# A change to a kernel

A Trainium2 kernel in raw Bass. Each change is traced through the code before it is run; then its result is given, and at the end why.

## The inputs

The reference program's inputs, by name, type and shape:

~~~text
x: float32 [8, 256, 512]
ctx_2048: float32 [8, 256, 512]
L0_xattn_Wq: float32 [512, 512]
L0_xattn_Wk: float32 [128, 512]
L0_xattn_Wv: float32 [128, 512]
L0_xattn_Wfc: float32 [512, 512]
L0_xattn_bfc: float32 [512]
L0_ffn_gate_weight: float32 [8, 512]
L0_ffn_gate_w: float32 [8, 352, 512]
L0_ffn_up_w: float32 [8, 352, 512]
L0_ffn_down_w: float32 [8, 512, 352]
L0_ffn_sh_gate_w: float32 [704, 512]
L0_ffn_sh_up_w: float32 [704, 512]
L0_ffn_sh_down_w: float32 [512, 704]
~~~

## The kernel

This version passes the check below. Parts that the changes do not touch are left out, as marked.

~~~python
from contextlib import ExitStack
import concourse.bass as bass
from concourse import mybir
F32 = mybir.dt.float32
BF16 = mybir.dt.bfloat16
I32 = mybir.dt.int32
F16 = mybir.dt.float16
ALU = mybir.AluOpType
ACT = mybir.ActivationFunctionType
AX = mybir.AxisListType
P = 128
D = 512
KD = D // P
BATCH, SEQ = 8, 256
T = BATCH * SEQ
TILES = T // P
# ... lines 17 to 20 left out
NE, F = 8, 352
SH = 2
FT = [(0, 128), (128, 128), (256, 96)]
# ... lines 24 to 28 left out
NF = len(FT)
FP = NF * P
DN_W = NF * D
ROOT_BITS = float(0x5F3759DF + (15 << 23))
SLOTS = 2 * T // P + NE - 1
BLOCKS, BT = 4, 512
# ... lines 35 to 40 left out
SIDES, SIDE = 2, P // 2
MG, HH, UB = 2, 2, BT // SEQ
# ... lines 43 to 45 left out
XT_BANKS = (6, 7, 1, 2)
Q_BANKS = ((1, 2, 3, 4),) * 3 + ((2, 3, 4, 2),)
# ... lines 48 to 51 left out
VW = 32
# ... lines 53 to 55 left out
EARLY = TILES // 2
CUT_W = 8
PA, PB, PC = SH * EARLY, SLOTS, SH * (TILES - EARLY)
def build(nc, x, ctxT, wqT, wkvT, wfcT, bfc, gwT, wgu, wdn, out):
# ... lines 60 to 74 left out
    with ExitStack() as ctx:
# ... lines 76 to 79 left out
        psum = ctx.enter_context(nc.psum_tensor("psum", [P, 8 * 512], F32))
        bank = [psum[:, i * 512:(i + 1) * 512] for i in range(8)]
# ... lines 82 to 94 left out
        def ring_turn(i):
            return RING[:i].count(RING[i])
# ... lines 97 to 186 left out
        y_scale = stats[:, 0, 0:4]
# ... lines 188 to 224 left out
        gather_1, gather_2, res_out = [[words((TILES * j + q) * D, D) for q in range(TILES)] for j in range(3)]
        res_out[0:3] = [zero_row[:], ln16_sb[:], dn_tail[:]]
# ... lines 227 to 229 left out
        h16 = [h[:].bitcast(F16).rearrange("p (s f) -> p s f", s=2) for h in h_sb]
# ... lines 231 to 233 left out
        hT = [sb(f"hT{i}", [P, 2, NF, P], F16) for i in range(2)]
        route = sb("route", [P, 3, TILES, NE])
        logits, score, pos = route[:, 0], route[:, 1], route[:, 2]
        ident16 = tri[:].bitcast(F16)[:, 0:P]
# ... lines 238 to 249 left out
        w1 = sb("w1", [P, TILES])
        w2 = sb("w2", [P, TILES])
# ... lines 252 to 270 left out
        y_factor, h_high, h_cut = sem("y_factor"), sem("h_high"), sem("h_cut")
        hT_ld = [sem(f"hT_ld{s}") for s in range(2)]
        consts = sem("consts")
        step = sem("step")
# ... lines 275 to 318 left out
        x2_ld, sx_ld, MAX_SEEN = max_ld[0:2], max_ld[2:4], 16 * CUTS // 4
        SX_SEEN = MAX_SEEN + 16 * EARLY // 2
        base_st = [sem(f"base_st{s}") for s in range(2)]
        g_ready, u_ready, sil_done = sem("g_ready"), sem("u_ready"), sem("sil_done")
        dn_done, y_evac = sem("dn_done"), sem("y_evac")
        slot_ld = [sem(f"slot_ld{s}") for s in range(2)]
        xt_ready, xt_evac = sem("xt_ready"), sem("xt_evac")
        y_st = [sem(f"y_st{s}") for s in range(2)]
        lx_ld, LX_SEEN = c_ld, (16, 32)
        cx2_ld, CX2_SEEN = c_first, 32
        gat_ld = [sem(f"gat_ld{q}") for q in range(4)]
        out_done = sem("out_done")
        out_st, OUT_SEEN = x_ld + [w_q], (32, 16, 16, 0)
        B0, C0 = PA, PA + PB
        GU_BANKS = [(0, 1), (2, 3)]
        Y_BANKS = [4, 5]
# ... lines 335 to 344 stand in the diff
        @block.sync
        def _(sp):
            def load_ctx(n):
                s = n % 2
                if n >= 2:
                    sp.wait_ge(v_ready, n - 1)
                if n == 0:
                    for k in range(KD):
                        sp.dma_start(wkv_sb[:, k, :], wkvT[:, k, :]).then_inc(c_first[k], 16)
                        sp.dma_start(cxT[s][:, k, :], ctxT[n, :, k, :]).then_inc(c_first[k], 16)
                else:
                    sp.dma_start(cxT[s], ctxT[n]).then_inc(c_ld[s], 16)
            def load_x_block(n):
                if n >= 3:
                    sp.wait_ge(xT_ready, TPB * (n - 2))
# ... lines 360 to 386 left out
            def load_down(e):
                if e < NE - 1:
                    sp.dma_start(dn_raw(e + 1), wdn[e]).then_inc(dn_ld_late if e in (5, 6) else dn_ld, 16)
                else:
                    for j, to in enumerate((zero_row, ln16_sb, dn_tail)):
                        sp.dma_start(to[:], wdn[e, :, j * D:(j + 1) * D]).then_inc(dn_ld_last, 16)
            def load_unit(n, m, sides=range(SIDES)):
                for side in sides:
                    for i in range(len(PARTS_Q)):
                        at = SIDE * side + HD * i
                        sp.dma_start(
                            q_st[m][at:at + HD].rearrange("d g h t -> d (g h t)"),
                            q_parts[PARTS_Q[i], m, bass.ds(n, 1)]
                            .rearrange("o (d a x) t -> (o a) d (x t)", d=HD, a=SIDES)[side]).then_inc(st_ld[m], 16)
# ... lines 401 to 447 left out
            for u in range(12, 16):
                if u + 2 < UNITS:
                    nm_rows(u + 2)
                for i in {12: (0, 1, 2), 13: (3, 4)}.get(u, ()):
# ... lines 452 to 510 left out
            def h_rows(w):
                s = w % 2
                sp.wait_ge(h_cut, w + 1)
                if w >= 2:
                    sp.wait_ge(dn_done, w - 1)
                sp.dma_start(hT[s][:].rearrange("p a j t -> p (a j) t"), h_sb[s][:].bitcast(F16),
                             transpose=True).then_inc(hT_ld[s], 16)
# ... lines 518 to 528 left out
            def store_base(t, s):
                sp.wait_ge(y_evac, 2 * t + 2)
# ... lines 531 to 533 left out
            for w in range(B0):
                t, c = w // 2, w % 2
                if c == 1 and 2 <= t < EARLY - 2:
# ... lines 537 to 549 left out
                    sp.wait_ge(fc_ready, TILES)
                    sp.wait_ge(xb_done, TILES)
                if w == 6:
                    sp.wait_ge(u_ready, 4)
                if 1 <= w < 8:
                    load_down(w - 1)
                if w == 2 * (EARLY - 3) + 1:
                    sp.wait_ge(table_ready, 1)
                    load_down(NE - 1)
                if w >= 5 and c == 1 and t < EARLY:
                    sp.wait_ge(base_st[t % 2], 16 * ((t - 2) // 2 + 1))
                    load_res_x2(t, t % 2)
            def load_late(m, s):
                sp.dma_start(late_xT[s], tile_of(xnT_dram, m + EARLY)).then_inc(lx_ld[s], 16)
            def store_slots(n, s):
                sp.wait_ge(y_evac, B0 + 1 + n)
# ... lines 566 to 573 stand in the diff
                sp.wait_ge(u_ready, B0 + m - 1)
                sp.dma_start(xT[s].rearrange("p (k t) -> p k t", t=P), x16[s], transpose=True).then_inc(sx_ld[s], 16)
            def load_pair(m, side):
                if m < EARLY:
                    load_res(m + side * EARLY, 2 * m + side)
            for w in range(B0, C0):
                if w == B0:
                    store_base(EARLY - 2, 0)
                h_rows(w)
                if w == B0 + 1:
                    store_base(EARLY - 1, 1)
                if w >= B0 + 2:
                    store_slots(w - B0 - 2, w % 2)
                m = w - B0 + 3
                if FIRST_ROWS <= m < SLOTS:
                    slot_rows(m, m % 2)
                if w == C0 - 8:
                    sp.wait_ge(dn_cut, SH + NE)
                    for s in range(2):
                        sp.wait_ge(base_st[s], 16 * EARLY // 2)
                    load_pair(0, 0)
                if w == C0 - 7:
                    load_pair(0, 1)
                if w == C0 - 6:
                    load_pair(1, 0)
                if m == SLOTS + 1:
# ... lines 600 to 633 stand in the diff
                sp.wait_ge(out_st[q], OUT_SEEN[q] + 16 * EARLY // 2)
        @block.gpsimd
        def _(pool):
            def select(out_, pattern, op, base_, mult_):
                nc.gpsimd.affine_select(out=out_, in_=out_, compare_op=op, fill=0.0, base=base_,
                                        pattern=pattern, channel_multiplier=mult_).then_inc(pstep, 1)
            for s in range(2):
                nc.gpsimd.memset(h_sb[s][:], 0.0)
            nc.gpsimd.memset(zero_row[:], 0.0).then_inc(consts, 1)
            nc.gpsimd.memset(ident[:], 1.0)
            nc.gpsimd.memset(tri[:], 1.0)
            nc.gpsimd.memset(lower[:], 1.0)
            nc.gpsimd.memset(ones[:], 1.0).then_inc(pstep, 1)
            pool.wait_ge(pstep, 1)
            select(ident[:], [[-1, P]], ALU.is_equal, 0, 1)
            select(tri[:], [[1, P]], ALU.is_gt, 0, -1)
# ... lines 650 to 660 left out
            for s in range(4):
                for side in range(SIDES):
                    nc.gpsimd.memset(k_st[s][SIDE * side + SIDE // 2:SIDE * (side + 1)], ONE).then_inc(kones, 1)
# ... lines 664 to 709 left out
            def add_bias(i):
                pool.wait_ge(xb_ld[i % 2], i // 2 * 16 + 16)
                nc.gpsimd.tensor_tensor(xb_sb[i % 2], xb_sb[i % 2], bfc_sb, ALU.add).then_inc(xb_done, 1)
# ... lines 713 to 724 left out
            def dn_second(e, count, pieces):
                pool.wait_ge(dn_high, count)
                n = DN_W // len(pieces)
                for j, raw in enumerate(pieces):
                    scaled = nc.gpsimd.tensor_tensor(raw, raw, dn_scale[:, e:e + 1].broadcast_to([P, n]), ALU.mult)
                scaled.then_inc(dn_scaled, 1)
                pool.wait_ge(dn_scaled, count)
                for j, raw in enumerate(pieces):
# ... lines 733 to 751 left out
            nc.gpsimd.iota(lane_iota, [[1, P]], base=0, channel_multiplier=0,
                           allow_small_or_imprecise_dtypes=True).then_inc(iotas, 1)
            nc.gpsimd.iota(tok_id, [[P, TILES]], base=0, channel_multiplier=1,
                           allow_small_or_imprecise_dtypes=True).then_inc(iotas, 1)
            def gather_slot(m):
                if m >= 2:
                    pool.wait_ge(xt_ready, m - 1)
                nc.gpsimd.indirect_dma_start(
                    out=slot_in[m % 2], out_offset=None, in_=xn2_rows,
                    in_offset=bass.IndirectOffsetOnAxis(ap=slot_tok[:, m:m + 1], axis=0)).then_inc(slot_ld[m % 2], 16)
            pool.wait_ge(toks_done, 1)
            for s in range(2):
                pool.wait_ge(xn2_stored[s], FREE + 16 * TILES // 2)
            for m in range(SLOTS):
                gather_slot(m)
            for s in range(2):
# ... lines 768 to 774 stand in the diff
                for to, idx in ((gather_1[q], p1_i), (gather_2[q], p2_i)):
                    nc.gpsimd.indirect_dma_start(
                        out=to, out_offset=None, in_=slot_y,
                        in_offset=bass.IndirectOffsetOnAxis(ap=idx[:, t:t + 1], axis=0)).then_inc(gat_ld[q % 4], 16)
        @block.scalar
        def _(act):
            act.dma_start(x_in[0], x_blocks[0]).then_inc(x_ld[0], 16)
            for stored in parts_st + lnt_stored:
                act.sem_inc(stored, FREE)
            act.wait_ge(consts, 2)
            def cut_first(n, l):
                par, uses = (KQ * n + l) % 3, (KQ * n + l) // 3
                act.wait_ge(kq_ready, KQ * n + l + 1)
                if l == 0:
                    act.wait_ge(kq_scaled, n + 2)
                act.wait_ge(parts_st[par], FREE + 16 * uses)
# ... lines 791 to 809 left out
            def wq_first(m):
                cols = slice(m * P, (m + 1) * P)
# ... lines 812 to 905 left out
            def dn_first(e, pieces):
                for j, raw in enumerate(pieces):
# ... lines 908 to 929 left out
            def silu(w, par, n, inv):
                act.wait_ge(g_ready, w + 1)
                if not (isinstance(w, int) and w < 2):
                    act.wait_ge(hT_ld[par], n * 16)
                nc.scalar.activation(silu_out[par], two_parts(bank[GU_BANKS[par][0]]), ACT.Silu, scale=inv).then_inc(sil_done, 1)
            def square(w, par):
                act.wait_ge(h_raw, w + 1)
                nc.scalar.activation(bank[GU_BANKS[par][0]][:, 0:F], bank[GU_BANKS[par][1]][:, 0:F], ACT.Square,
                                     accum_out=h_sum[:, par:par + 1]).then_inc(h_square, 1)
            def hidden_high(w, par):
                act.wait_ge(h_factor, w + 1)
                nc.scalar.activation(h16[par][:, 0, 0:F], bank[GU_BANKS[par][1]][:, 0:F], ACT.Copy,
# ... lines 942 to 952 left out
            def unit(w, par, n, inv, between=None):
                silu(w, par, n, inv)
                if between is not None:
# ... lines 956 to 960 left out
            silu(0, 0, 0, shared_inv(0))
# ... lines 962 to 965 left out
            silu(1, 1, 0, shared_inv(1))
# ... lines 967 to 971 left out
            assert TOTAL % 2 == 1 and B0 % 2 == 0 and C0 % 2 == 1
            for w in range(2, B0):
                unit(w, w % 2, w // 2, shared_inv(w % 2), None if w < CUT_W else lambda: cut_down(w - CUT_W))
            def routed_unit(j, par, n):
                unit(j + B0, par, n, inv_now[:, par, 0:1])
            def x_high(m, s, n, seen):
                act.wait_ge(slot_ld[s], n * 16 + 16)
                if seen is not None:
# ... lines 980 to 982 left out
            for j in range(1, 3):
                routed_unit(j, j % 2, (B0 + j) // 2)
                m = j + 3
                act.wait_ge(base_st[m % 2], 16 * EARLY // 2)
# ... lines 987 to 996 left out
            with act.Fori(C0 // 2, (TOTAL - 1) // 2) as i:
                for par in range(2):
                    unit(i * 2 + (par + 1), 1 - par, i + par, shared_inv(par))
            act.wait_ge(dn_done, TOTAL - 2)
            act.wait_ge(xt_ready, SLOTS + 1)
            nc.scalar.copy(hT[0][:, 0, :, :], last_hT[0]).then_inc(h_high, 1)
        @block.tensor
        def _(pe):
            def project_k(n):
# ... lines 1006 to 1008 left out
                for k in range(KD):
                    if n == 0:
                        pe.wait_ge(c_first[k], 32)
                    mm = nc.tensor.matmul(bank[0], wkv_sb[:, k, 0:P], cxT[n % 2][:, k, :], start=(k == 0), stop=(k == KD - 1))
                mm.then_inc(kq_ready, 1)
            def project_v(n, a):
                for k in range(KD):
                    mm = nc.tensor.matmul(bank[5][:, a * P:(a + 1) * P], cxT[n % 2][:, k, a * P:(a + 1) * P],
                                          wkv_sb[:, k, P:2 * P], start=(k == 0), stop=(k == KD - 1))
                if a == TPB - 1:
                    mm.then_inc(v_ready, 1)
            def project_q(n, m, between=None):
# ... lines 1021 to 1030 left out
                for k in range(KD):
                    for i, (xp, wp) in enumerate(((0, 0), (0, 1), (1, 0))):
                        mm = nc.tensor.matmul(bank[Q_BANKS[n][m]], wq16[:, wp, k, m * P:(m + 1) * P], xnT[n % 2][:, xp, k, :],
                                              start=(k == 0 and i == 0), stop=(k == KD - 1 and i == 2))
                    if k == KD - 1:
                        mm.then_inc(kq_ready, 1)
                    if between is not None and k % 2 == 1:
# ... lines 1038 to 1043 left out
            def max_fill(v, s, j, qt, banks=(0, 2)):
# ... lines 1045 to 1048 left out
                for side in reversed(range(SIDES)):
                    for h in range(HH):
                        lo, hi = SIDE * side, SIDE * side + STACK
                        mm = nc.tensor.matmul(bank[banks[qt] + side][:, h * SEQ:(h + 1) * SEQ],
# ... lines 1053 to 1055 left out
                mm.then_inc(max_ready, 1)
            def unit_ready(v, s, n):
                pe.wait_ge(st_ld[s], (n + 1) * (16 * 2 * SIDES * len(PARTS_Q)))
            def max_transpose(v, par, to):
                pe.wait_ge(max_done, v * (2 * UG) + 2 * UG)
                nc.tensor.transpose(bank[to][0:NM, MXT:MXT + P], mx[par], ident[:]).then_inc(mxt_ready, 1)
            def x_transpose(n, a):
# ... lines 1063 to 1068 left out
                for k in range(KD):
                    tr = nc.tensor.transpose(bank[XT_BANKS[a]][:, k * P:(k + 1) * P],
                                             x_in[n % 3][:, a, k * P:(k + 1) * P], ident[:])
                tr.then_inc(xT_ready, 1)
            for n in range(BLOCKS):
                last = n == BLOCKS - 1
# ... lines 1075 to 1088 left out
                else:
                    if last:
                        pe.wait_ge(rest_done, n * KQ + 4)
                        max_transpose(0, 0, to=3)
# ... lines 1093 to 1111 left out
            def score_fill(G, f):
                u, j = G // UG, G % UG
                s, g, b, kt, side = u % 4, j // UB, j % UB, f // 2, f % 2
                if G * FILLS + f >= 2:
                    pe.wait_ge(exp_done, G * FILLS + f - 1)
                lo, hi = SIDE * side, SIDE * side + ROWS
                nc.tensor.matmul(bank[4 + side].rearrange("p (h t) -> p h t", h=HH),
# ... lines 1119 to 1121 left out
            def pv_part(G, kt):
# ... lines 1123 to 1128 left out
                for c in range(HPG):
                    mm = nc.tensor.matmul(bank[6][VW * c:VW * (c + 1), 0:SEQ], v_now,
                                          probs[G % 2][:, kt, c * SEQ:(c + 1) * SEQ],
                                          start=(kt == 0), stop=(kt == 1), tile_position=(0, VW * c))
                if kt == 1:
                    mm.then_inc(pv_ready, 1)
            def pair_transpose(G):
# ... lines 1136 to 1142 left out
                for b in range(UB):
                    for qt in range(2):
                        tr = nc.tensor.transpose(bank[7][:, (2 * b + qt) * P:(2 * b + qt + 1) * P],
                                                 o_raw[(G + b) % 4][:, qt * P:(qt + 1) * P], ident[:])
                tr.then_inc(ot_ready, 1)
# ... lines 1148 to 1192 left out
            def ot_transpose(t, r, n):
# ... lines 1194 to 1197 left out
                for k in range(KD):
                    tr = nc.tensor.transpose(bank[s][:, k * P:(k + 1) * P], a_in[r][:, k * P:(k + 1) * P], ident[:])
                tr.then_inc(ota_ready, 1)
            def out_project(t, s):
# ... lines 1202 to 1204 left out
                for k in range(KD):
                    mm = nc.tensor.matmul(bank[2 + s][:], oT[s][:, k, :], wfc_sb[:, k, :],
                                          start=(k == 0), stop=(k == KD - 1))
                mm.then_inc(fc_ready, 1)
            def ln_transpose(t, s):
# ... lines 1210 to 1212 left out
                for k in range(KD):
                    tr = nc.tensor.transpose(bank[4 + s][:, k * P:(k + 1) * P], xn2_sb[s][:, k * P:(k + 1) * P],
                                             ident[:])
                tr.then_inc(lnt_ready, 1)
            def gate(t, s):
# ... lines 1218 to 1220 left out
                for k in range(KD):
                    mm = nc.tensor.matmul(bank[6 + s][:, 0:NE], lnT[s][:, k * P:(k + 1) * P], gw_sb[:, k, :],
                                          start=(k == 0), stop=(k == KD - 1))
                mm.then_inc(gate_ready, 1)
# ... lines 1225 to 1261 left out
            def gate_up(w, par, x_T, gu):
                if not (isinstance(w, int) and w < 2):
                    pe.wait_ge(h_cut, w - 1)
                for which, ready in ((0, g_ready), (1, u_ready)):
                    for k in range(KD):
                        for n, (xp, wp) in enumerate(((0, 0), (0, 1), (1, 0))):
                            mm = nc.tensor.matmul(bank[GU_BANKS[par][which]][:, 0:F],
                                                  x_T[:, xp * D + k * P:xp * D + (k + 1) * P], gu(wp, k, which),
                                                  start=(k == 0 and n == 0), stop=(k == KD - 1 and n == 2))
                    mm.then_inc(ready, 1)
            def down(w, par, n, dn):
                pe.wait_ge(hT_ld[par], n * 16 + 16)
                if not (isinstance(w, int) and w < 2):
                    pe.wait_ge(y_evac, w - 1)
                for j in range(NF):
                    for n, (hp, wp) in enumerate(((0, 0), (0, 1), (1, 0))):
                        mm = nc.tensor.matmul(bank[Y_BANKS[par]][:], hT[par][:, hp, j, :], dn(wp, j),
                                              start=(j == 0 and n == 0), stop=(j == NF - 1 and n == 2))
                mm.then_inc(dn_done, 1)
# ... lines 1281 to 1285 left out
            def shared_dn(c):
                return lambda part, j: dn_place(NE + c, part)[:, j * D:(j + 1) * D]
# ... lines 1288 to 1297 left out
            def early_down(t, c):
                down(t * 2 + c, c, t, shared_dn(c))
# ... lines 1300 to 1320 left out
            def fill_table():
                pe.wait_ge(hot_ready, 1)
                for n in range(2 * TILES):
                    mm = nc.tensor.matmul(bank[XT_BANK][:, 2 * P:2 * P + SLOTS], lane_hot[:, n, :],
                                          block_tok[n // TILES][:, n % TILES, :], start=(n == 0), stop=(n == 2 * TILES - 1))
                mm.then_inc(table_ready, 1)
            def early_tile(t, s, n, first=None, second=None):
                early_up(t, s, n, 0)
                if first is not None:
# ... lines 1330 to 1332 left out
                if second is not None:
# ... lines 1334 to 1339 left out
            early_tile(EARLY - 2, 0, EARLY // 2 - 1)
            def slot_transpose(m, s, n):
# ... lines 1342 to 1344 left out
                for k in range(KD):
                    tr = nc.tensor.transpose(bank[XT_BANK][:, k * P:(k + 1) * P], slot_in[s][:, k * P:(k + 1) * P],
                                             ident[:])
                tr.then_inc(xt_ready, 1)
            def slot_up(m, s, n=None):
                pe.wait_ge(xt_evac, m + 1)
                if n is not None:
# ... lines 1352 to 1355 left out
            early_tile(EARLY - 1, 1, EARLY // 2 - 1, first=lambda: slot_transpose(0, 0, 0),
# ... lines 1357 to 1361 left out
            early_down(EARLY - 1, 0)
            slot_transpose(2, 0, 1)
            slot_up(1, 1)
            early_down(EARLY - 1, 1)
# ... lines 1366 to 1378 left out
            def late_up(m, s, n, c):
                if c == 0:
                    pe.wait_ge(lx_ld[s], n * 16 + (16 + LX_SEEN[s]))
                gate_up(m * 2 + (C0 + c), (C0 + c) % 2, late_xT[s], shared_gu(c))
            def late_down(m, c):
                down(m * 2 + (C0 + c), (C0 + c) % 2, m + (C0 + c) // 2, shared_dn(c))
            late_up(0, 0, 0, 0)
            slot_down(SLOTS - 2, 1, (SLOTS - 2) // 2)
            late_up(0, 0, 0, 1)
            slot_down(SLOTS - 1, 0, (SLOTS - 1) // 2)
            late_up(1, 1, 0, 0)
            late_down(0, 0)
            late_up(1, 1, 0, 1)
            late_down(0, 1)
            with pe.Fori(1, (TILES - EARLY) // 2) as i:
                for r in range(2):
                    m = i * 2 + r
                    late_up(m, r, i, 0)
# ... lines 1397 to 1416 stand in the diff
                count = [0]
                def link(ins):
                    count[0] += 1
                    ins.then_inc(step, 1)
                    dve.wait_ge(step, start + count[0])
                link.count = count
                return link
            def newton(link, n, r):
                v, sd, a, b = var_e[:, 0:n], std[:, 0:n], rs_a[:, 0:n], rs_b[:, 0:n]
                link(nc.vector.reciprocal(a, sd))
                if n == 1:
                    link(nc.vector.tensor_scalar(b, a, a, v, ALU.mult, ALU.mult))
                else:
                    link(nc.vector.tensor_tensor(b, a, a, ALU.mult))
                    link(nc.vector.tensor_tensor(b, b, v, ALU.mult))
                link(nc.vector.tensor_scalar(b, b, -0.5, 1.5, ALU.mult, ALU.add))
# ... lines 1433 to 1440 left out
            LN2_STEPS = 6
            link = first_link = chain(0)
            def norm_block(n):
# ... lines 1444 to 1452 left out
                nc.vector.tensor_scalar(var_e[:], mean_var[:, :, 1], EPS, None, ALU.add).then_inc(var_done, 1)
# ... lines 1454 to 1461 left out
            def reduce(v, par, j, qt, banks=(0, 2)):
                dve.wait_ge(max_ready, v * (2 * UG) + (2 * j + qt + 1))
                to = mx[par].rearrange("p (a g h b q) -> p a g h b q", a=SIDES, g=MG, h=HH, b=UB)
                nc.vector.tensor_reduce(to[:, :, j // UB, :, j % UB, qt],
# ... lines 1466 to 1477 left out
            def top_scale(i, c, at):
                col = slice(c, c + 1)
# ... lines 1480 to 1483 left out
                if c == WQ:
                    link(nc.vector.tensor_scalar(kq_exp[:, col], bits, 0.5, float(127 << 22), ALU.mult, ALU.add))
# ... lines 1486 to 1488 left out
                nc.vector.tensor_scalar(kq_scale_i[:, col], kq_exp[:, col], -1.0, float((2 * 127 + top) << 23), ALU.mult, ALU.add)
# ... lines 1490 to 1499 left out
            def xT_rest(n, a):
                dve.wait_ge(xT_high, n * TPB + a + 1)
                here = slice(a * P, (a + 1) * P)
                nc.vector.scalar_tensor_tensor(xnT[n % 2][:, 1, :, here], bank[XT_BANKS[a]].rearrange("p (k t) -> p k t", k=KD),
                                               X_SCALE, xnT[n % 2][:, 0, :, here], ALU.mult, ALU.subtract).then_inc(xT_free, 1)
# ... lines 1505 to 1513 left out
            def wq_rest(m):
                cols = slice(m * P, (m + 1) * P)
# ... lines 1516 to 1519 left out
            for n in range(BLOCKS):
                v = n - 2
                if n == 0:
                    k_top(0)
                    dve.wait_ge(wq_squared, 2)
                    nc.vector.tensor_tensor(kq_max[:, WQ:WQ + 1], wq_squares[:, 0:1], wq_squares[:, 1:2],
                                            ALU.add).then_inc(wq_square, 1)
# ... lines 1527 to 1565 left out
            links = first_link.count[0]
# ... lines 1567 to 1583 left out
            link = chain(links)
            def expert_scales():
                dve.wait_ge(w_max_tt, 1)
                link(nc.vector.tensor_scalar(w_max[:], bank[7][:, P:P + NE + SH], 2.0 ** -100, None, ALU.max))
                link(nc.vector.tensor_scalar(w_exp[:], w_max[:].bitcast(I32), 0.5, float(127 << 22), ALU.mult, ALU.add))
                link(nc.vector.tensor_scalar(w_exp[:], w_exp[:], 0x7F800000, None, ALU.bitwise_and))
                nc.vector.tensor_scalar(w_scale_i[:], w_exp[:], -1.0, float((2 * 127 + TOP_EXP) << 23), ALU.mult, ALU.add)
# ... lines 1591 to 1615 left out
            links += link.count[0]
# ... lines 1617 to 1623 left out
            def residual_norm(t, s, n):
                link = chain(t * LN2_STEPS + links)
# ... lines 1626 to 1634 left out
                nc.vector.tensor_tensor(x2_sb[s], bank[2 + s][:], residual, ALU.add).then_inc(x2_done, 1)
# ... lines 1636 to 1638 left out
                nc.vector.tensor_scalar(var_e[:, 0:1], mv[:, s, 1:2], EPS, None, ALU.add).then_inc(var_done, 1)
# ... lines 1640 to 1645 left out
            def down_scales(link):
# ... lines 1647 to 1649 left out
                nc.vector.tensor_scalar(dn_scale_i[:], dn_exp[:], -1.0, float((2 * 127 + TOP_EXP) << 23), ALU.mult, ALU.add)
# ... lines 1651 to 1658 left out
            link = chain(links + 2 * LN2_STEPS)
            down_scales(link)
            links += link.count[0]
# ... lines 1662 to 1671 left out
            link = route_link = chain(links + LN2_STEPS * TILES)
# ... lines 1673 to 1675 left out
            def hidden(w, par, inv):
                dve.wait_ge(u_ready, w + 1)
                dve.wait_ge(sil_done, w + 1)
                up = two_parts(bank[GU_BANKS[par][1]])
                nc.vector.scalar_tensor_tensor(up, up, inv, silu_out[par], ALU.mult, ALU.mult).then_inc(h_raw, 1)
            def hidden_factor(w, par):
                dve.wait_ge(h_square, w + 1)
                nc.vector.tensor_scalar(h_scale_i[:, par:par + 1], h_sum[:, par:par + 1].bitcast(I32), -0.5, ROOT_BITS,
                                        ALU.mult, ALU.add).then_inc(h_factor, 1)
                dve.wait_ge(h_factor, w + 1)
                nc.vector.reciprocal(h_root[:, par:par + 1], h_scale[:, par:par + 1]).then_inc(h_rooted, 1)
            def hidden_low(w, par):
                dve.wait_ge(h_high, w + 1)
                nc.vector.scalar_tensor_tensor(h16[par][:, 1, 0:F], bank[GU_BANKS[par][1]][:, 0:F], h_scale[:, par:par + 1],
                                               h16[par][:, 0, 0:F], ALU.mult, ALU.subtract).then_inc(h_cut, 1)
            def down_factor(w, par, inv, col, summed=None):
                dve.wait_ge(h_rooted, w + 1)
                if summed is not None:
                    dve.wait_ge(y_evac, summed)
                nc.vector.tensor_scalar(y_scale[:, col:col + 1], h_root[:, par:par + 1], inv, None, ALU.mult).then_inc(y_factor, 1)
            def add_down(w, par, col, to):
                dve.wait_ge(dn_done, w + 1)
                dve.wait_ge(y_factor, w + 1)
                nc.vector.scalar_tensor_tensor(to, bank[Y_BANKS[par]][:], y_scale[:, col:col + 1], to,
                                               ALU.mult, ALU.add).then_inc(y_evac, 1)
# ... lines 1701 to 1706 left out
            def softmax_out():
                dve.wait_ge(soft_exp, 1)
                link(nc.vector.tensor_reduce(t_tile[:, 1, :], score, AX.X, ALU.add))
# ... lines 1710 to 1721 left out
            def rank_groups():
                link(nc.vector.tensor_tensor(equal, equal, bc(lower[:, 0:GR, 0:GR], 1, TILES), ALU.mult))
                link(nc.vector.tensor_tensor(before, before, equal, ALU.add))
                link(nc.vector.tensor_reduce(grank[:], before, AX.X, ALU.add))
            def mask_groups():
# ... lines 1727 to 1730 left out
                link(nc.vector.tensor_scalar(reverse[:], iota_f[:, 0:NE], -1.0, float(NE), ALU.mult, ALU.add))
# ... lines 1732 to 1738 left out
            def without_first():
                link(nc.vector.scalar_tensor_tensor(pos, run_a[:], -2.0, score, ALU.mult, ALU.add))
            def selected():
                nc.vector.tensor_tensor(sel[:], run_a[:], run_b[:], ALU.add).then_inc(sel_done, 1)
                dve.wait_ge(sel_done, 1)
                link(nc.vector.tensor_tensor(wsel[:], score, sel[:], ALU.mult))
            def running_sums():
# ... lines 1746 to 1750 left out
                while d < TILES:
                    nc.vector.tensor_copy(dst[:, 0:d, :], src[:, 0:d, :])
                    link(nc.vector.tensor_tensor(dst[:, d:, :], src[:, d:, :], src[:, 0:TILES - d, :], ALU.add))
                    src, dst, d = dst, src, 2 * d
                return src, tot, pre
            def expert_tiles(src):
# ... lines 1757 to 1759 left out
                link(nc.vector.tensor_reduce(cnt[:, 0, :], full, AX.X, ALU.add))
                link(nc.vector.tensor_copy(cnt[:, 1, :], cnt[:, 0, :]))
            def expert_starts():
                a, b, d = 1, 2, 1
                while d < NE:
                    nc.vector.tensor_copy(cnt[:, b, 0:d], cnt[:, a, 0:d])
                    link(nc.vector.tensor_tensor(cnt[:, b, d:], cnt[:, a, d:], cnt[:, a, 0:NE - d], ALU.add))
# ... lines 1767 to 1770 left out
            def place(src, tot, pre):
                link(nc.vector.tensor_tensor(pos, src[:], tot, ALU.subtract))
                link(nc.vector.tensor_tensor(pos, pos, pre, ALU.add))
                link(nc.vector.tensor_tensor(pos, pos, bc(cnt[:, 3, :], 1, TILES), ALU.add))
                link(nc.vector.tensor_tensor(pos, pos, sel[:], ALU.mult))
            def place_pairs():
                nc.vector.tensor_reduce(t_tile[:, 0, :], pos, AX.X, ALU.max)
                link(nc.vector.tensor_reduce(t_tile[:, 1, :], pos, AX.X, ALU.add))
# ... lines 1779 to 1782 left out
            def token_weights():
                link(nc.vector.tensor_tensor(run_a[:], run_a[:], wsel[:], ALU.mult))
                nc.vector.tensor_reduce(w1[:], run_a[:], AX.X, ALU.add)
                link(nc.vector.tensor_tensor(run_b[:], wsel[:], run_a[:], ALU.subtract))
                link(nc.vector.tensor_reduce(w2[:], run_b[:], AX.X, ALU.add))
            cmp_e = tile_cmp[:].rearrange("p (m e) -> p m e", e=NE)
            def slot_ends(tile_ends):
                ends = bc(tile_ends, 1, SLOTS + 1)
                link(nc.vector.tensor_tensor(cmp_e, bc(iota_f[:], 2, NE), ends, ALU.is_ge))
                link(nc.vector.tensor_reduce(slot_e[:, 0, :], cmp_e, AX.X, ALU.add))
# ... lines 1793 to 1799 left out
            def slot_scales(which):
                link(nc.vector.tensor_reduce(inv_slot[:, :, which], picked, AX.X, ALU.add))
# ... lines 1802 to 1817 left out
            def block_tokens(c):
                last = nc.vector.tensor_tensor(block_tok[c], block_tok[c], bc(tok_id, 2, SLOTS), ALU.mult)
                if c == 1:
                    last.then_inc(hot_ready, 1)
# ... lines 1822 to 1828 left out
            def dn_second(e, pieces):
                dve.wait_ge(dn_high, SH + e + 1)
                n = DN_W // len(pieces)
                for j, raw in enumerate(pieces):
# ... lines 1833 to 1835 left out
            def early_sum(w):
# ... lines 1837 to 1839 left out
                else:
                    dve.wait_ge(y_evac, w)
                add_down(w, c, w % 4, tok_in[t % 2])
# ... lines 1843 to 1845 left out
            def early_hidden(w):
                hidden(w, w % 2, shared_inv(w % 2))
                if w >= 3:
                    early_sum(w - 3)
                hidden_factor(w, w % 2)
# ... lines 1851 to 1918 left out
            def slot_evac(m, s):
                dve.wait_ge(xt_ready, m + 1)
# ... lines 1921 to 1926 left out
            def slot_result(m, s, n):
                dve.wait_ge(dn_done, m + (B0 + 1))
                dve.wait_ge(y_factor, m + (B0 + 1))
                dve.wait_ge(y_st[s], n * 16 + FREE)
                nc.vector.tensor_scalar(mid[s], bank[Y_BANKS[s]][:], y_scale[:, s:s + 1], None, ALU.mult).then_inc(y_evac, 1)
            def slot_unit(m, s):
                hidden(m + B0, s, inv_now[:, s, 0:1])
                hidden_factor(m + B0, s)
# ... lines 1935 to 1949 left out
            def slot_inv(m, s):
                dve.wait_ge(y_factor, m + (B0 - 1))
                nc.vector.tensor_copy(inv_now[:, s:s + 1, :], inv_slot[:, bass.ds(m, 1), :]).then_inc(xt_evac, 1)
            def x_low(m, s):
                dve.wait_ge(x_cut_high, m + (1 - FIRST_ROWS))
                nc.vector.scalar_tensor_tensor(x16[s][:, D:2 * D], slot_in[s], X_SCALE, x16[s][:, 0:D],
                                               ALU.mult, ALU.subtract).then_inc(xt_ready, 1)
# ... lines 1957 to 1970 left out
                    slot_result(i * 2 + (1 + r), 1 - r, i + r)
                    slot_factor(i * 2 + (3 + r), 1 - r)
                    x_low(i * 2 + (6 + r), r)
            for m in range(SLOTS - 4, SLOTS):
                if m + 1 < SLOTS:
                    slot_inv(m + 1, (m + 1) % 2)
                slot_unit(m, m % 2)
                slot_result(m - 2, m % 2, (m - 2) // 2)
                slot_factor(m, m % 2)
                if m + 3 < SLOTS:
                    x_low(m + 3, (m + 3) % 2)
            def early_out(m, half):
                q, n = 2 * m, m // 2
                dve.wait_ge(cx2_ld[q % 4], n * 16 + (16 + CX2_SEEN))
                dve.wait_ge(gat_ld[q % 4], n * 32 + 32)
# ... lines 1986 to 2009 stand in the diff
                hidden(m * 2 + (C0 + c), (C0 + c) % 2, shared_inv(c))
                hidden_factor(m * 2 + (C0 + c), (C0 + c) % 2)
            def late_low(m, c):
                hidden_low(m * 2 + (C0 + c), (C0 + c) % 2)
            def late_factor(m, c):
                par = (C0 + c) % 2
# ... lines 2016 to 2022 stand in the diff
                late_low(0, c)
                slot_result(m, m % 2, m // 2)
                late_factor(0, c)
            late_unit(1, 0)
            late_low(1, 0)
            late_sum(0, 0)
            late_factor(1, 0)
            late_unit(1, 1)
            late_low(1, 1)
            early_out(0, None)
# ... lines 2033 to 2073 stand in the diff
        return np.ascontiguousarray(w.T.reshape(KD, P, -1).transpose(1, 0, 2))
    def dims_first(w):
        return np.ascontiguousarray(w.reshape(GROUPS, HD, D).transpose(1, 0, 2).reshape(-1, D))
    def sides_first(w):
        return np.ascontiguousarray(w.reshape(KD, MG, SIDES, HH, HD, D).transpose(0, 4, 2, 1, 3, 5).reshape(-1, D))
    ctxT = np.ascontiguousarray(ctx.reshape(T, D).T.reshape(KD, P, BLOCKS, BT).transpose(2, 1, 0, 3))
    gates = np.concatenate([gate_w, sh_gate.reshape(SH, F, D)])
    ups = np.concatenate([up_w, sh_up.reshape(SH, F, D)])
    gu = np.stack([gates, ups], 1)
    gu = gu.reshape(NE + SH, 2, F, KD, P).transpose(0, 4, 3, 1, 2).reshape(NE + SH, P, GU_W)
    downs = np.concatenate([down_w, sh_down.reshape(D, SH, F).transpose(1, 0, 2)]).transpose(0, 2, 1)
    padded = np.zeros((NE + SH, FP, D), np.float32)
    padded[:, 0:F] = downs
    dn = padded.reshape(NE + SH, NF, P, D).transpose(0, 2, 1, 3).reshape(NE + SH, P, DN_W)
    return {
        "x": np.ascontiguousarray(x.reshape(T, D)), "ctxT": ctxT, "wqT": contraction_first(sides_first(Wq)),
# ... lines 2090 to 2108 left out
~~~

## The check

Each version is built for the chip and then run in the instruction-level simulator with its race detector on. The run must end, and the outputs must be finite and agree with the reference within bounds. A version can fail by a data race, a semaphore race, a deadlock, NaN or inf, wrong values, a read of memory that it has not written, or a refusal by the build. The simulator fills memory that was never written with NaN and refuses most reads of bytes that still belong to an earlier tile.

## Change 1, to the kernel above

~~~diff
--- before.py
+++ after.py
@@ -335,10 +335,15 @@
         last_hT = [bank[6 + a].bitcast(F16)[:, 0:FP].rearrange("p (j t) -> p j t", j=NF) for a in range(2)]
         XT_BANK, FIRST_ROWS = 7, 4
         TOTAL = PA + PB + PC
+        last_y = [bank[b] for b in GU_BANKS[TOTAL % 2]]
+        SUM_FIRST = 2
+        EARLY_AT = {(1, 1): (0,), (2, 1): (1,), (3, 0): (2,), (4, 0): (3, 4), (5, 0): (5,), (6, 0): (6,), (7, 0): (7,)}
         def early_done(m):
-            return 2 * m if m < 3 else 2 * m - 1
+            return min(2 * m, m + SUM_FIRST)
         def late_done(m):
-            return 2 * m + 1 if m < 2 else 2 * m + 2
+            return 2 * m + 1
+        def late_summed(m):
+            return C0 + 2 * m + 2
         def shared_inv(c):
             return w_inv[:, NE + c:NE + c + 1]
         block = ctx.enter_context(nc.Block())
@@ -566,8 +571,7 @@
                 sp.dma_start(tile_of(slot_y_tiles, n), mid[s]).then_inc(y_st[s], 16)
             def load_res(t, q):
                 sp.dma_start(res_out[q], tile_of(x2_dram, t)).then_inc(cx2_ld[q % 4], 16)
-            def store_out(t, done, q):
-                sp.wait_ge(out_done, done + 1)
+            def store_out(t, q):
                 sp.dma_start(tile_of(out_tiles, t), gather_2[q]).then_inc(out_st[q % 4], 16)
             def slot_rows(m, s):
                 sp.wait_ge(xt_ready, m + 1)
@@ -600,34 +604,36 @@
                     for s in range(2):
                         sp.wait_ge(sx_ld[s], SX_SEEN + 16 * len(range(FIRST_ROWS + s, SLOTS, 2)))
                         load_late(s, s)
-            def store_pair(m, side):
-                store_out(m + side * EARLY, late_done(m) if side else early_done(m), 2 * m + side)
+            def store_early(m):
+                sp.wait_ge(out_done, early_done(m) + 1)
+                store_out(m, 2 * m)
+            def store_late(m):
+                if m < SUM_FIRST:
+                    sp.wait_ge(out_done, late_done(m) + 1)
+                else:
+                    sp.wait_ge(y_evac, late_summed(m))
+                store_out(m + EARLY, 2 * m + 1)
             for w in range(C0, TOTAL):
                 m, c = (w - C0) // 2, (w - C0) % 2
                 if w < TOTAL - 1:
                     h_rows(w)
-                if c == 0 and m >= 2:
-                    store_pair(m - 2, 1)
-                    if m < EARLY - 1:
-                        load_pair(m, 1)
+                if c == 0 and 2 <= m < 2 + SUM_FIRST:
+                    store_late(m - 2)
+                    load_pair(m, 1)
                 if c == 1 and m + 2 < EARLY:
                     sp.wait_ge(u_ready, w + 1)
                     load_late(m + 2, m % 2)
-                if c == 1 and 1 <= m < EARLY - 1:
-                    side_m = m - 1 if m < 3 else m
-                    store_pair(side_m, 0)
-                    load_pair(side_m + 2, 0)
-                if c == 0 and m == EARLY - 1:
-                    load_pair(m, 1)
-                if c == 0 and m == 3:
-                    store_pair(2, 0)
-                    load_pair(4, 0)
+                for e in EARLY_AT.get((m, c), ()):
+                    store_early(e)
+                    load_pair(e + 2, 0)
+                if c == 1 and SUM_FIRST < m < EARLY - 1:
+                    store_late(m - 1)
+                    load_pair(m + 1, 1)
                 if m == 0:
                     store_slots(w - B0 - 2, w % 2)
                     if c == 1:
                         load_pair(1, 1)
-            store_pair(EARLY - 1, 0)
-            store_pair(EARLY - 2, 1)
+            store_late(EARLY - 2)
             sp.wait_ge(y_evac, TOTAL)
             sp.dma_start(tile_of(out_tiles, TILES - 1), gather_2[TILES - 1]).then_inc(out_st[3], 16)
             for q in range(4):
@@ -768,7 +774,9 @@
                 pool.wait_ge(y_st[s], FREE + 16 * ((SLOTS + 1 - s) // 2))
             for q in range(2 * EARLY):
                 t, m = q // 2 + q % 2 * EARLY, q // 2 - 2
-                if q >= 4:
+                if q >= 4 and q % 2 and m >= SUM_FIRST:
+                    pool.wait_ge(y_evac, late_summed(m))
+                elif q >= 4:
                     pool.wait_ge(out_done, (late_done(m) if q % 2 else early_done(m)) + 1)
                 elif q > 0:
                     pool.wait_ge(u_ready, C0 + 2 + q)
@@ -1397,20 +1405,31 @@
                     late_down(m - 1, 0)
                     late_up(m, r, i, 1)
                     late_down(m - 1, 1)
-            late_down(TILES - EARLY - 1, 0)
-            pe.wait_ge(h_cut, TOTAL)
-            for a in range(2):
-                for j in range(NF):
-                    tr = nc.tensor.transpose(last_hT[a][:, j, :], h16[0][:, a, j * P:(j + 1) * P], ident16)
-            tr.then_inc(xt_ready, 1)
+            def last_transposes():
+                pe.wait_ge(h_cut, TOTAL)
+                for a in range(2):
+                    for j in range(NF):
+                        tr = nc.tensor.transpose(last_hT[a][:, j, :], h16[0][:, a, j * P:(j + 1) * P], ident16)
+                tr.then_inc(xt_ready, 1)
+            m, par = TILES - EARLY - 1, (TOTAL - 2) % 2
+            pe.wait_ge(hT_ld[par], (m + C0 // 2) * 16 + 16)
+            pe.wait_ge(y_evac, TOTAL - 3)
+            for j in range(NF):
+                for n, (hp, wp) in enumerate(((0, 0), (0, 1), (1, 0))):
+                    mm = nc.tensor.matmul(bank[Y_BANKS[par]][:], hT[par][:, hp, j, :], shared_dn(0)(wp, j),
+                                          start=(j == 0 and n == 0), stop=(j == NF - 1 and n == 2))
+                    if (j, n) == (1, 1):
+                        last_transposes()
+            mm.then_inc(dn_done, 1)
             pe.wait_ge(h_high, TOTAL + 1)
             pe.wait_ge(h_cut, TOTAL + 1)
-            pe.wait_ge(y_evac, TOTAL - 2)
-            for j in range(NF):
-                for n, (hp, wp) in enumerate(((0, 0), (0, 1), (1, 0))):
-                    mm = nc.tensor.matmul(bank[Y_BANKS[0]][:], hT[0][:, hp, j, :], shared_dn(1)(wp, j),
-                                          start=(j == 0 and n == 0), stop=(j == NF - 1 and n == 2))
-            mm.then_inc(dn_done, 1)
+            for half in range(2):
+                here = slice(half * D // 2, (half + 1) * D // 2)
+                for j in range(NF):
+                    for n, (hp, wp) in enumerate(((0, 0), (0, 1), (1, 0))):
+                        mm = nc.tensor.matmul(last_y[half][:, 0:D // 2], hT[0][:, hp, j, :], shared_dn(1)(wp, j)[:, here],
+                                              start=(j == 0 and n == 0), stop=(j == NF - 1 and n == 2))
+                mm.then_inc(dn_done, 1)
         @block.vector
         def _(dve):
             def chain(start):
@@ -1986,24 +2005,43 @@
                 if half != 1:
                     nc.vector.scalar_tensor_tensor(res_out[q], gather_1[q], w1[:, m:m + 1], res_out[q],
                                                    ALU.mult, ALU.add).then_inc(step, 1)
+                    steps[0] += 1
                 if half != 0:
-                    dve.wait_ge(step, links4 + early_done(m) + 1)
+                    dve.wait_ge(step, steps[0])
                     nc.vector.scalar_tensor_tensor(gather_2[q], gather_2[q], w2[:, m:m + 1], res_out[q],
                                                    ALU.mult, ALU.add).then_inc(out_done, 1)
-            def late_sum(m, c):
+            def late_sum(m, c, to=None):
                 q, n = 2 * m + 1, m // 2
                 if c == 0:
                     dve.wait_ge(cx2_ld[q % 4], n * 16 + (16 + CX2_SEEN))
                 else:
                     dve.wait_ge(y_evac, m * 2 + (C0 + 1))
-                add_down(m * 2 + (C0 + c), (C0 + c) % 2, (C0 + c) % 2, res_out[q])
+                if to is not None:
+                    dve.wait_ge(step, steps[0])
+                add_down(m * 2 + (C0 + c), (C0 + c) % 2, (C0 + c) % 2, res_out[q] if to is None else to)
+            def late_gathered(m, half, summed):
+                q, n, t = 2 * m + 1, m // 2, m + EARLY
+                if half != 1:
+                    if summed:
+                        dve.wait_ge(y_evac, m * 2 + (C0 + 1))
+                    dve.wait_ge(cx2_ld[q % 4], n * 16 + (16 + CX2_SEEN))
+                    dve.wait_ge(gat_ld[q % 4], n * 32 + 32)
+                    nc.vector.scalar_tensor_tensor(res_out[q], gather_1[q], w1[:, t:t + 1], res_out[q],
+                                                   ALU.mult, ALU.add).then_inc(step, 1)
+                    steps[0] += 1
+                if half != 0:
+                    dve.wait_ge(step, steps[0])
+                    nc.vector.scalar_tensor_tensor(gather_2[q], gather_2[q], w2[:, t:t + 1], res_out[q],
+                                                   ALU.mult, ALU.add).then_inc(step, 1)
+                    steps[0] += 1
             def late_out(m):
                 q, n, t = 2 * m + 1, m // 2, m + EARLY
                 dve.wait_ge(y_evac, m * 2 + (C0 + 2))
                 dve.wait_ge(gat_ld[q % 4], n * 32 + 32)
                 nc.vector.scalar_tensor_tensor(res_out[q], gather_1[q], w1[:, t:t + 1], res_out[q],
                                                ALU.mult, ALU.add).then_inc(step, 1)
-                dve.wait_ge(step, links4 + late_done(m) + 1)
+                steps[0] += 1
+                dve.wait_ge(step, steps[0])
                 nc.vector.scalar_tensor_tensor(gather_2[q], gather_2[q], w2[:, t:t + 1], res_out[q],
                                                ALU.mult, ALU.add).then_inc(out_done, 1)
             def late_unit(m, c):
@@ -2016,7 +2054,7 @@
                 down_factor(m * 2 + (C0 + c), par, shared_dn_inv(c), par, m * 2 + (C0 + c - 1))
             token_weights()
             nc.vector.tensor_copy(ident16, ident[:])
-            links4 = links + LN2_STEPS * TILES + route_link.count[0]
+            steps = [links + LN2_STEPS * TILES + route_link.count[0]]
             for c in range(2):
                 m = SLOTS - 2 + c
                 late_unit(0, c)
@@ -2033,41 +2071,57 @@
             late_sum(0, 1)
             late_factor(1, 1)
             last = EARLY - 1
-            for m in range(2, EARLY):
+            for m in range(2, last):
                 late_unit(m, 0)
                 late_low(m, 0)
-                late_out(m - 2)
+                if m < 2 + SUM_FIRST:
+                    late_out(m - 2)
                 late_sum(m - 1, 0)
                 late_factor(m, 0)
-                if m == 3:
-                    early_out(2, None)
-                if m == last:
+                for e in EARLY_AT.get((m, 0), ()):
+                    early_out(e, None)
+                if m == last - 1:
+                    hidden(m * 2 + (C0 + 1), (C0 + 1) % 2, shared_inv(1))
                     early_out(last, 0)
-                    hidden(m * 2 + (C0 + 1), (C0 + 1) % 2, shared_inv(1))
-                    early_out(last, 1)
                     hidden_factor(m * 2 + (C0 + 1), (C0 + 1) % 2)
-                    late_low(m, 1)
                 else:
                     late_unit(m, 1)
-                    late_low(m, 1)
-                    early_out(m - 1 if m < 3 else m, None)
-                late_sum(m - 1, 1)
+                late_low(m, 1)
+                if m > SUM_FIRST:
+                    late_gathered(m - 1, None, True)
+                    late_sum(m - 1, 1, gather_2[2 * m - 1])
+                else:
+                    for e in EARLY_AT.get((m, 1), ()):
+                        early_out(e, None)
+                    late_sum(m - 1, 1)
                 late_factor(m, 1)
-            late_out(last - 1)
+            m, to, q = last, gather_2[2 * last - 1], TILES - 1
+            hidden(m * 2 + C0, C0 % 2, shared_inv(0))
+            early_out(last, 1)
+            hidden_factor(m * 2 + C0, C0 % 2)
+            late_low(m, 0)
+            late_gathered(m - 1, None, False)
+            late_sum(m - 1, 0, to)
+            late_factor(m, 0)
+            hidden(m * 2 + (C0 + 1), (C0 + 1) % 2, shared_inv(1))
+            late_gathered(m, 0, False)
+            hidden_factor(m * 2 + (C0 + 1), (C0 + 1) % 2)
+            late_low(m, 1)
+            late_sum(m - 1, 1, to)
             dve.wait_ge(xt_ready, SLOTS + 1)
             nc.vector.tensor_copy(hT[0][:, 1, :, :], last_hT[1]).then_inc(h_cut, 1)
-            m, q = last, TILES - 1
-            dve.wait_ge(cx2_ld[q % 4], m // 2 * 16 + (16 + CX2_SEEN))
-            dve.wait_ge(gat_ld[q % 4], m // 2 * 32 + 32)
-            link = chain(links4 + late_done(m - 1) + 1)
-            link(nc.vector.scalar_tensor_tensor(res_out[q], gather_1[q], w1[:, TILES - 1:TILES], res_out[q],
-                                                ALU.mult, ALU.add))
-            link(nc.vector.scalar_tensor_tensor(gather_2[q], gather_2[q], w2[:, TILES - 1:TILES], res_out[q],
-                                                ALU.mult, ALU.add))
-            for c in range(2):
-                if c == 1:
-                    dve.wait_ge(y_evac, TOTAL - 1)
-                add_down(TOTAL - 2 + c, (C0 + c) % 2, (C0 + c) % 2, gather_2[q])
+            late_factor(m, 1)
+            late_gathered(m, 1, False)
+            late_sum(m, 0, gather_2[q])
+            par = (C0 + 1) % 2
+            dve.wait_ge(y_evac, TOTAL - 1)
+            dve.wait_ge(y_factor, TOTAL)
+            for half in range(2):
+                here = slice(half * D // 2, (half + 1) * D // 2)
+                dve.wait_ge(dn_done, TOTAL + half)
+                done = nc.vector.scalar_tensor_tensor(gather_2[q][:, here], last_y[half][:, 0:D // 2], y_scale[:, par:par + 1],
+                                                      gather_2[q][:, here], ALU.mult, ALU.add)
+            done.then_inc(y_evac, 1)
 def _inputs(x, ctx, Wq, Wk, Wv, Wfc, bfc, gate, gate_w, up_w, down_w, sh_gate, sh_up, sh_down):
     import numpy as np
     def contraction_first(w):
~~~

### Trace

1. Hunks in order.
 - Constants: `last_y`, `SUM_FIRST = 2`, `EARLY_AT`, new `early_done`, `late_done`, `late_summed`.
 - SP: `store_out` loses its wait. `store_early` and `store_late` replace `store_pair`, and the loads/stores over w = 55..70 are rescheduled (`cx2_ld`, `out_st`).
 - Pool: odd gathers with m >= 2 wait on `y_evac`.
 - PE: the `hT` transposes (banks 6, 7) move inside down(69) (bank 5). The last down goes in two halves to `last_y`, each incrementing `dn_done`.
 - DVE: a `steps` counter replaces `links4`, `late_gathered` is new, late sums may go to `gather_2`, and the tail is reordered.

2. Numbers: TILES 16, EARLY 8, SLOTS 39, B0 16, C0 55, TOTAL 71. A late unit is w = 55+2m+c. `GU_BANKS[71 % 2]` gives banks 2, 3. Unit 70 uses GU banks 0, 1; unit 69 uses 2, 3.

3. Does the order of `out_done` match the new formulas? DVE order is:
 - early 0 (index 0); m=2: late 0 (1), early 1 (2); m=3: late 1 (3), early 2 (4);
 - (4,0): early 3, 4 (5, 6); (5,0): early 5 (7); (6,0): early 6 (8); then `early_out(last, 1)` (9).

 `min(2m, m+2)` gives 0,2,4,5,6,7,8,9 and `late_done` gives 1,3. They agree.

4. `y_evac`: 16 early, 39 slot and 16 late increments make 71. `late_summed(2)` = 61, and `late_sum(2, 1)` is w=60, whose add brings 61. `late_summed(6)` = 69, the add of w=68. In the tail, w=69 brings 70 and the final pair of adds increments once, giving 71, which matches `sp.wait_ge(y_evac, TOTAL)`.

5. Are all tiles loaded and stored once?
 - Early loads: 0 and 1 before the loop, then e+2 for e=0..5.
 - Late loads: 0; 1 at w=56; 2, 3 at (2,0), (3,0); 4..7 at (3,1)..(6,1).
 - Late stores: 0, 1 at (2,0), (3,0); 2..5 at (3,1)..(6,1); 6 and 7 after the loop.

 Each `out_st[q]` gets four stores, 64, as its final wait counts.

6. Can two loads share one `cx2_ld` in flight? Tile m+2 reuses the semaphore of m. `store_early(e)` waits for `out_done` before `load_pair(e + 2, 0)`. `store_late(m - 1)` waits for `y_evac` before `load_pair(m + 1, 1)`; for m=3 that is 61, after late 2 consumed its load. The Pool guards likewise: q=9 reuses `gat_ld[1]` of q=5 and waits 61; q=11, 13, 15 wait 63, 65, 67. The full increment of the former DMA has been consumed each time.

7. Could these waits form a cycle?
 - (3,1), w=62: SP has issued `h_rows(62)` and `load_late(5, 1)`, then waits `y_evac` 61. That needs down(60), whose hT came from `h_rows(60)`, and gather 5, released by `out_done` 2. It progresses.
 - (4,0): `early_out(4)` needs gather 8 (`out_done` 5, reached in (3,0)) and load 4, issued at SP (3,0) after `out_done` 5.
 - (5,0): `late_sum(4, 0)` needs load (4,1), issued after 61. `early_out(5)` needs gather 10: 61, then `out_done` 6.
 - (6,1): `early_out(7,0)` needs gather 14, behind gather 13 at `y_evac` 65 from (5,1) and `out_done` 8. Load 7 came after `out_done` 8.
 - Tail: `late_gathered(m, 0, False)` needs gather 15 and load (7,1), both at `y_evac` 67, the add of w=66 made in (6,1).

 No DVE step waits for its own later work.

8. Transposes inside down(69): can `pe.wait_ge(h_cut, TOTAL)` hang it? h_cut 71 is `late_low(m, 1)` for w=70. Before it, DVE waits for `dn_done` 68 only (`late_sum(6, 0)`), which is down(67), already issued. gate_up(70) precedes on PE and needs h_cut 69. ACT's silu(70) needs 35 loads of `hT_ld[0]`, the last being `h_rows(68)`. `late_sum(6, 1)` comes after h_cut 71 and needs `dn_done` 69 = down(68), earlier on PE. Nothing needs down(69) first, so this stays live.

9. Do the transposes disturb the open group? The Trainium skill's PSUM page says clearing covers the written bank and its quadrants; the group is in bank 5, the transposes in 6 and 7. `j` and `tr` in `last_transposes` are locals, so the outer loop and `mm` are intact. The y_evac wait is 68, equal to w-1 for w=69, and the hT wait is (7+27)*16+16 = 560, 35 loads of `hT_ld[1]`.

10. Writing `hT[0]`: ACT waits `dn_done` 69 before its copy. DVE's copy follows `late_sum(m - 1, 1, to)`, which waits 69 in `add_down`. down(68), the last reader, is finished in both cases.

11. Banks 2, 3 for the last down: the removed `y_evac` wait protected bank 4, no longer written. Earlier users are silu, square and hidden_high of 69 on ACT and hidden and hidden_low of 69 on DVE. `h_high` 72 and `h_cut` 72 come after all of them in order. Does DVE meet PE in one bank? Half 0 is read from bank 2 after `dn_done` 71 while PE writes bank 3; half 1 waits 72. The bank-collision rule in the Trainium skill's PSUM page is kept. Operands are legal: 256 fp32 columns, one PSUM input to each DVE instruction.

12. Sums and ordering. Late 2..5: res gets c=0; `late_gathered(..., True)` waits `y_evac` 2m+56 before touching res. Then gather_2 = g2*w2 + res after `step`; `late_sum` waits `steps[0]` before adding c=1. Late 6 and 7 add both to gather_2; c=1 waits for c=0's `y_evac` (68; 70 at the end). All contributions occur once. `steps` starts at the old `links4`, after `token_weights`, and each new step increment adds one.

13. `y_scale` reuse: `late_factor(m, 1)` writes column 0 after `y_evac` 69, the add of w=68. The last add reads `par` = 56%2 = 0 after `y_factor` 71. `late_sum(7, 0)` reads column 1, untouched. Is half 0's write covered by half 1's increment? The skill calls VectorE's queue strict FIFO, with a pipeline flush after each op, and the halves are disjoint slices. `block_tokens(0)` is covered for PE by the increment of `block_tokens(1)` in the same way.

14. The region under `words` is defined in left-out lines. The slightly earlier loads all come after the unit-55 boundary, when other tiles of that region are already being filled; nothing printed shows a later owner.

15. Weighing: counters, banks and waits close. The riskiest new access is the last down writing banks 2, 3 without a `y_evac` wait, closed by `pe.wait_ge(h_high, TOTAL + 1)` and `pe.wait_ge(h_cut, TOTAL + 1)`. The forecast is a pass.

Verdict before the run: it passes the check (chance of passing: 89 in 100).

### Result

The version passed the check. It also gave the right result on a Trainium2 chip.

## Why change 1 passed

A near version failed with a data race:

~~~text
PsumBankConflict: PSUM bank conflict (core 0): DVE READ(psum) and the earlier PE WRITE(psum) both use PSUM bank 2, partitions 0-31, and nothing orders them: the earlier instruction is PE instruction #4438 and engine DVE is only synchronized with PE instructions through #4429.
Prior Instruction I-8405 :  PE Matmult out=[dt.float32@psum_set+1280:[[4096, 128], [1, 256]]] in=[dt.float16@sb_weights_set+85248:[[87040, 128], [1, 256]], dt.float16@sb_hT0_set+640:[[768, 128], [1, 128]]] start_tensor_calc=False stop_tensor_calc=True tile_size=(128, 128) tile_position=(0, 0)  update:S[dn_done]++1
[cut]
~~~

From that version to this one:

~~~diff
--- before.py
+++ after.py
@@ -336,5 +336,5 @@
         XT_BANK, FIRST_ROWS = 7, 4
         TOTAL = PA + PB + PC
-        last_y = bank[GU_BANKS[TOTAL % 2][0]]
+        last_y = [bank[b] for b in GU_BANKS[TOTAL % 2]]
         SUM_FIRST = 2
         EARLY_AT = {(1, 1): (0,), (2, 1): (1,), (3, 0): (2,), (4, 0): (3, 4), (5, 0): (5,), (6, 0): (6,), (7, 0): (7,)}
@@ -1428,5 +1428,5 @@
                 for j in range(NF):
                     for n, (hp, wp) in enumerate(((0, 0), (0, 1), (1, 0))):
-                        mm = nc.tensor.matmul(last_y[:, here], hT[0][:, hp, j, :], shared_dn(1)(wp, j)[:, here],
+                        mm = nc.tensor.matmul(last_y[half][:, 0:D // 2], hT[0][:, hp, j, :], shared_dn(1)(wp, j)[:, here],
                                               start=(j == 0 and n == 0), stop=(j == NF - 1 and n == 2))
                 mm.then_inc(dn_done, 1)
@@ -2120,5 +2120,5 @@
                 here = slice(half * D // 2, (half + 1) * D // 2)
                 dve.wait_ge(dn_done, TOTAL + half)
-                done = nc.vector.scalar_tensor_tensor(gather_2[q][:, here], last_y[:, here], y_scale[:, par:par + 1],
+                done = nc.vector.scalar_tensor_tensor(gather_2[q][:, here], last_y[half][:, 0:D // 2], y_scale[:, par:par + 1],
                                                       gather_2[q][:, here], ALU.mult, ALU.add)
             done.then_inc(y_evac, 1)
~~~

The riskiest place is the split last down. DVE reads half 0 after `dve.wait_ge(dn_done, TOTAL + half)`, at 71, while PE may still run half 1, whose increment makes 72. Nothing makes PE wait for that read.

This version keeps the two apart by bank: `last_y = [bank[b] for b in GU_BANKS[TOTAL % 2]]` gives banks 2 and 3, and both engines use `last_y[half][:, 0:D // 2]`.

The near version put both halves in bank 2 with `last_y[:, here]`. Its message shows this. The PE write at `psum_set+1280` is element 1024 + 256, the second half of bank 2, in instruction #4438 with `stop_tensor_calc=True`. DVE is synchronized only through #4429. The gap of 9 equals the NF × 3 = 9 matmuls of one half, so #4429 is the end of half 0. Disjoint columns did not help.

The deciding rule is in the PSUM skill page and the message: two engines on one bank and quadrant need ordering, whatever the address.

Bank 3 is free for half 1 because unit 69's ACT and DVE accesses precede `pe.wait_ge(h_high, TOTAL + 1)` and `pe.wait_ge(h_cut, TOTAL + 1)`. The passing kernel before the change had one last group in bank 4 and one `dn_done` increment after it, so no read met a write. The near version on a chip: not run.

The trace in hindsight. The forecast was right. Step 11 decided it: it asked whether DVE and PE meet in one bank and closed it with bank 2 at 71 and bank 3 at 72. 

Recounted and holding: the `out_done` order 0 to 9, `late_summed` 61 to 69, the 560 of `hT_ld[1]`, `h_cut` 71 before down(69) ends, and `y_evac` 71.

Step 14 rested on left-out lines (`words`). In step 13, that half 1's increment covers half 0's write was argued from queue order and the flush; the VectorE page warns that the flush is no data-visibility fence, so this was partly inference. The simulator and chip passes show no failure from either.

To carry over. When an accumulation is split so that VectorE drains the first part while TensorE fills the next, check that the parts lie in different PSUM banks or quadrants; disjoint columns of one bank and quadrant still conflict unless a wait orders the read and the write.
